# A change to a kernel

A Trainium2 kernel in raw Bass. Each change is traced through the code before it is run; then its result is given, and at the end why.

## The inputs

From the reference program:

~~~python
kernel_name = 'mk_metaformer_d1_conv_nchw128_8407f7'
_drawn_inputs = setup_inputs
def setup_inputs(seed: int = 0):
    np.random.seed(seed)
    _w = jnp.asarray
    def _rec_inputs():
        import jax
        import jax.numpy as jnp
        _gk = jax.random.key(seed)
        x = -8.268e-05 + 0.9999 * jax.random.normal(jax.random.fold_in(_gk, 1), (32, 128, 112, 112), jnp.float32)
        return x
    x = _rec_inputs()
    def _L0_conv_setup():
        import jax, jax.numpy as jnp
        import numpy as np
        from jax import lax
        STRIDE = (1, 1)
        PAD = ((1, 1), (1, 1))
        def ste_sign(x, alpha):
            q = jnp.sign(x)
            e = jnp.tanh(alpha * x)
            return lax.stop_gradient(q - e) + e
        def dwconv(x, w, channels):
            return lax.conv_general_dilated(x, w, window_strides=STRIDE, padding=PAD, dimension_numbers=('NCHW', 'OIHW', 'NCHW'), feature_group_count=channels)
        key = jax.random.key(seed)
        k1, k2 = jax.random.split(key)
        x = jax.random.normal(k1, (32, 128, 112, 112), dtype=jnp.float32)
        weight = jax.random.normal(k2, (128, 1, 3, 3), dtype=jnp.float32)
        alpha_x = jnp.ones((), dtype=jnp.float32)
        alpha_w = jnp.ones((), dtype=jnp.float32)
        return {'x': x, 'weight': weight, 'alpha_x': alpha_x, 'alpha_w': alpha_w}
    _L0_conv_all = _L0_conv_setup()
    _L0_conv_in = {k: v for k, v in _L0_conv_all.items() if k in ('weight', 'alpha_x', 'alpha_w', )}
    del _L0_conv_all
    def _L0_ffn_setup():
        import jax, jax.numpy as jnp
        import numpy as np
        BN_EPS = 1e-05
        key = jax.random.key(seed)
        k1, k2, k3 = jax.random.split(key, 3)
        B, T, I, H = (64, 2048, 128, 128)
        x = jax.random.normal(k1, (B, T, I), dtype=jnp.float32)
        W = jax.random.normal(k2, (H, I), dtype=jnp.float32) * (1.0 / np.sqrt(I))
        V = jnp.linalg.qr(jax.random.normal(k3, (H, H), dtype=jnp.float32))[0]
        gamma = jnp.ones((H,), dtype=jnp.float32)
        beta = jnp.zeros((H,), dtype=jnp.float32)
        return {'x': x, 'W': W, 'V': V, 'gamma': gamma, 'beta': beta}
    _L0_ffn_all = _L0_ffn_setup()
    _L0_ffn_in = {k: v for k, v in _L0_ffn_all.items() if k in ('W', 'V', 'gamma', 'beta', )}
    del _L0_ffn_all
    return {
        "x": x,
        "L0_conv_weight": _L0_conv_in["weight"],
        "L0_conv_alpha_x": _L0_conv_in["alpha_x"],
        "L0_conv_alpha_w": _L0_conv_in["alpha_w"],
        "L0_ffn_W": _L0_ffn_in["W"],
        "L0_ffn_V": _L0_ffn_in["V"],
        "L0_ffn_gamma": _L0_ffn_in["gamma"],
        "L0_ffn_beta": _L0_ffn_in["beta"],
    }
def setup_inputs(seed=0):
    import zlib
    import numpy as np
    out = dict(_drawn_inputs(seed))
    spreads = {'L0_ffn_gamma': (1.0, 0.6), 'L0_ffn_beta': (0.0, 2.0)}
    factors = {'L0_ffn_V': 2.853}
    for name, (base, spread) in spreads.items():
        noise = np.random.default_rng([zlib.crc32(name.encode()), seed]).standard_normal(out[name].shape)
        drawn = base * np.exp(spread * noise) if base else spread * noise
        out[name] = jnp.asarray(drawn.astype(out[name].dtype))
    for name, factor in factors.items():
        out[name] = (out[name] * factor).astype(out[name].dtype)
    return out
~~~

## The kernel

This version passes the check below. Parts that the changes do not touch are left out, as marked.

~~~python
from contextlib import ExitStack
import concourse.bass as bass
from concourse import mybir
F32 = mybir.dt.float32
F32R = mybir.dt.float32r
BF16 = mybir.dt.bfloat16
I32 = mybir.dt.int32
ACT = mybir.ActivationFunctionType
ALU = mybir.AluOpType
AX = mybir.AxisListType
NB, CH, HT, WD = 32, 128, 112, 112
TAPS = 3
CL, WR = 8, 16
# ... lines 14 to 27 stand in the diff
        return
    eng.wait_ge(sem, count)
def conv_phase(nc, x, weight, x2, stat2):
    with ExitStack() as ctx:
        def sb(name, shape, dt=F32):
            return ctx.enter_context(nc.sbuf_tensor(name, shape, dt))
        def ps(name, shape, dt=F32):
            return ctx.enter_context(nc.psum_tensor(name, shape, dt))
        def sem(name):
            return ctx.enter_context(nc.semaphore(name))
        X = sb("X", [128, XBUFS, CC, TN])
# ... lines 39 to 72 stand in the diff
        var1_eps = sem("var1_eps")
        xn_ready, hi_ready, sg_ready, lo_ready = sem("xn_ready"), sem("hi_ready"), sem("sg_ready"), sem("lo_ready")
        conv_done, d_ready, d_added = sem("conv_done"), sem("d_ready"), sem("d_added")
        sq2_ready, sq2_added, x2_ready = sem("sq2_ready"), sem("sq2_added"), sem("x2_ready")
        stat2_summed, stat2_ready, stat2_stored = sem("stat2_summed"), sem("stat2_ready"), sem("stat2_stored")
        block = ctx.enter_context(nc.Block())
        LOAD = 16 * CL * BG
        x_rows = x.rearrange("b (cl cc) h w -> b cl h cc w", cc=CC)
# ... lines 81 to 86 stand in the diff
                top, bottom = isinstance(q, int) and q == 0, isinstance(q, int) and q == BANDS - 1
                lo, hi = (1 if top else 0), (WR - 1 if bottom else WR)
                for cl in range(CL):
                    for b in range(BG):
                        dst = X[cl * WR + lo:cl * WR + hi, buf].rearrange("p c (b w) -> p c b w", b=BG)[:, :, b]
                        src = x_rows[bass.ds(g * BG + b, 1), cl]
                        sp.dma_start(dst, src[0, bass.ds(BR * q - 1 + lo, hi - lo)]).then_inc(x_loaded, 16)
            def store_tile(q, g, buf):
                for cl in range(CL):
                    for b in range(BG):
                        src = X[cl * WR + 1:cl * WR + 1 + BR, buf].rearrange("p c (b w) -> p c b w", b=BG)[:, :, b]
                        sp.dma_start(x2_rows[cl, bass.ds(q, 1), bass.ds(g * BG + b, 1)][0, 0], src).then_inc(x2_stored, 16)
            def store_stats(q, g):
                for s in range(2):
                    src = stat_out[1:1 + BR, s].rearrange("p (b w) -> p b w", b=BG)
                    sp.dma_start(stat2_rows[s, bass.ds(q, 1)][0, :, bass.ds(g * BG, BG)], src).then_inc(stat2_stored, 16)
            sp.wait_ge(x_cleared, 3)
            for cl in range(CL):
# ... lines 105 to 149 stand in the diff
            for dy in range(TAPS):
                pool.wait_ge(masks_ready, step)
                nc.gpsimd.affine_select(out=diag[:, dy], in_=diag[:, dy], compare_op=ALU.not_equal, fill=1.0,
                                        base=1 - dy, pattern=[[-1, 128]], channel_multiplier=1).then_inc(masks_ready, 1)
                step += 1
                for base, cm, pat in ((0, 1, [[-WR, CL], [0, WR]]), (WR - 1, -1, [[WR, CL], [0, WR]])):
                    pool.wait_ge(masks_ready, step)
                    nc.gpsimd.affine_select(out=diag[:, dy].rearrange("p (c r) -> p c r", r=WR),
                                            in_=diag[:, dy].rearrange("p (c r) -> p c r", r=WR),
                                            compare_op=ALU.is_ge, fill=0.0, base=base, pattern=pat,
                                            channel_multiplier=cm).then_inc(masks_ready, 1)
                    step += 1
                for ro in (0, WR - 1):
                    pool.wait_ge(masks_ready, step)
                    nc.gpsimd.memset(diag[:, dy].rearrange("p (c r) -> p c r", r=WR)[:, :, ro], 0.0).then_inc(masks_ready, 1)
                    step += 1
            nc.gpsimd.memset(same_row[:, :], 0.0).then_inc(masks_ready, 1)
            nc.gpsimd.memset(row_mask[:, :], 1.0).then_inc(masks_ready, 1)
            nc.gpsimd.memset(eps1[:, :], LN1_EPS).then_inc(masks_ready, 1)
            step += 3
            for k in range(1 - CL, CL):
                pool.wait_ge(masks_ready, step)
                nc.gpsimd.affine_select(out=same_row[:, :], in_=same_row[:, :], compare_op=ALU.not_equal, fill=1.0 / CH,
                                        base=k * WR, pattern=[[-1, 128]], channel_multiplier=1).then_inc(masks_ready, 1)
                step += 1
            for cl in range(CL):
                for q, r in ((0, 0), (BANDS - 1, WR - 1)):
                    pool.wait_ge(masks_ready, step)
                    nc.gpsimd.affine_select(out=row_mask[:, q:q + 1], in_=row_mask[:, q:q + 1], compare_op=ALU.not_equal,
                                            fill=0.0, base=-(cl * WR + r), pattern=[[0, 1]],
                                            channel_multiplier=1).then_inc(masks_ready, 1)
                    step += 1
            pool.wait_ge(masks_ready, step)
# ... lines 183 to 230 stand in the diff
            nc.scalar.activation(band_sg[:, :, :, :].rearrange("p c d m -> p (c d m)"),
# ... lines 232 to 308 stand in the diff
            for cc in range(CC):
                for dx in range(TAPS):
                    for dy in range(TAPS):
                        w1 = wcol[:, cc, dy * TAPS + dx:dy * TAPS + dx + 1]
                        if dy == 0:
                            i = nc.vector.tensor_scalar(full[:, cc, dx], diag[:, dy], w1, None, ALU.mult)
                        else:
                            dve.wait_ge(rstd_step, n)
                            i = nc.vector.scalar_tensor_tensor(full[:, cc, dx], diag[:, dy], w1, full[:, cc, dx],
                                                               ALU.mult, ALU.add)
                        i.then_inc(rstd_step, 1)
                        n += 1
            base = n
            dve.wait_ge(rstd_step, base)
            nc.vector.tensor_copy(band_hi[:, :, :, :].rearrange("p c d m -> p (c d m)"),
                                  full.rearrange("p c d m -> p (c d m)")).then_inc(full_ready, 1)
            dve.wait_ge(full_ready, 1)
            nc.vector.tensor_tensor(band_lo[:, :, :, :].rearrange("p c d m -> p (c d m)"),
                                    full.rearrange("p c d m -> p (c d m)"),
# ... lines 328 to 366 stand in the diff
                else:
# ... lines 368 to 468 stand in the diff
            tile(0, False, True, True)
            with pe.Fori(1, TILES - 2) as t:
                tile(pe.snap(t), True, True, True)
            tile(TILES - 2, True, True, False)
            tile(TILES - 1, True, False, False)
            sum_stats2(TILES - 1)
STEPS = 8
BLOCKS = WD // STEPS
QUAD = 4
IMG_GROUPS = 2
IMGS = NB // IMG_GROUPS
COLS = IMGS * BANDS
PARTS = 3
HALF = BLOCKS // 2
WINDOW_BUFS = 3
TOLERANCE = 2.0 ** -22
def rstd_phase(nc, stat2, rparts):
    with ExitStack() as ctx:
        def sb(name, shape, dt=F32):
            return ctx.enter_context(nc.sbuf_tensor(name, shape, dt))
        def sem(name):
            return ctx.enter_context(nc.semaphore(name))
        moments = sb("moments", [COLS, 2, IMG_GROUPS, BR, WD])
        rstd = sb("rstd", [COLS, IMG_GROUPS, BR, WD])
        work = sb("work", [COLS, IMG_GROUPS, BR, WD])
        ident = sb("ident_r", [128, 128])
        left = sb("left", [WD, BR * IMG_GROUPS, COLS])
        part = [sb(f"part{i}", [WD, BR * IMG_GROUPS, COLS], BF16) for i in range(PARTS)]
        per_bank = 512 // COLS
        banks = BR * IMG_GROUPS // per_bank
        turned = ctx.enter_context(nc.psum_tensor("turned", [WD, banks, per_bank, COLS], F32))
        loaded, ident_ready, squared, var_ready, seeded = (sem(n) for n in ("loaded", "ident_ready", "squared", "var_ready", "seeded"))
        step, rstd_ready, turned_ready, left_ready, parts_stored = (sem(n) for n in ("step", "rstd_done", "turned_ready", "left_ready", "parts_stored"))
        part_ready = sem("part_ready")
        block = ctx.enter_context(nc.Block())
        flat = lambda t: t.rearrange("p g r w -> p (g r w)")
        @block.sync
        def _(sp):
            src = stat2.rearrange("s r (g b) q w -> s g (b q) r w", g=IMG_GROUPS)
            for s in range(2):
                for g in range(IMG_GROUPS):
                    sp.dma_start(moments[:, s, g], src[s, g]).then_inc(loaded, 16)
            dst = rparts.rearrange("r g p j s c -> p (j s) (r g) c")
            for i in range(PARTS):
                sp.wait_ge(part_ready, 1 + i)
                sp.dma_start(dst[i], part[i][:, :, :]).then_inc(parts_stored, 16)
            sp.wait_ge(parts_stored, 16 * PARTS)
        @block.gpsimd
        def _(pool):
            nc.gpsimd.memset(ident[:, :], 0.0).then_inc(ident_ready, 1)
            pool.wait_ge(ident_ready, 1)
            nc.gpsimd.affine_select(out=ident[:, :], in_=ident[:, :], compare_op=ALU.not_equal, fill=1.0, base=0,
                                    pattern=[[-1, 128]], channel_multiplier=1).then_inc(ident_ready, 1)
        @block.scalar
        def _(act):
# ... lines 524 to 571 left out
    for part in range(PARTS):
# ... lines 573 to 576 left out
def statistics_phase(nc, x2, rparts, W, V, gamma, beta, wT, vT, bias_q):
    with ExitStack() as ctx:
        def sb(name, shape, dt=F32):
            return ctx.enter_context(nc.sbuf_tensor(name, shape, dt))
        def sem(name):
            return ctx.enter_context(nc.semaphore(name))
        quads = WD // QUAD
        total = BR * IMG_GROUPS * quads
        X = sb("X_stat", [128, IMG_GROUPS, COLS, WD])
        R = sb("R_stat", [128, IMG_GROUPS, BLOCKS, COLS], BF16)
# ... lines 587 to 646 left out
        def _(dve):
# ... lines 648 to 656 left out
            def body(row, g, j, first):
                for i in range(2):
# ... lines 659 to 663 left out
                    src = X[:, g, :, bass.ds(j * STEPS + i * QUAD, QUAD)].rearrange("p c s -> p s c")
# ... lines 665 to 717 left out
def scan_phase(nc, x2, rparts, wT, vT, bias_q, out):
    with ExitStack() as ctx:
        def sb(name, shape, dt=F32):
            return ctx.enter_context(nc.sbuf_tensor(name, shape, dt))
        def sem(name):
            return ctx.enter_context(nc.semaphore(name))
        X = sb("X_scan", [128, WINDOW_BUFS, COLS, WD])
        R = sb("R_scan", [128, WINDOW_BUFS, BLOCKS, COLS], BF16)
        T = sb("T_scan", [128, IMG_GROUPS, 2, QUAD, COLS])
        Y = sb("Y", [128, IMG_GROUPS, STEPS, COLS])
# ... lines 728 to 735 left out
        both = range(IMG_GROUPS)
# ... lines 737 to 757 left out
        def run_bodies(eng, u, parity, groups, then, body, before_last=None):
            def place(u, parity, g, b):
                window = (u + 1 - g) // 2
                return (IMG_GROUPS * window + g) % WINDOW_BUFS, (parity + 1 - g) % 2 * HALF + b
# ... lines 762 to 796 left out
        def one_by_one_sync(sp):
            src = x2.rearrange("c r b q w -> r q c b w")
            dst = out.rearrange("b c (q r) w -> q r c b w", r=BR)
            def row(n, q, r):
                before, through = sp.snap(n * 16 + 16), sp.snap((n + 1) * BLOCKS + 1)
# ... lines 802 to 821 left out
        def one_by_one_vector(dve):
            nc.vector.memset(y_seq[:, STEPS - 1], 0.0).then_inc(q_y, 1)
            nc.vector.memset(small[:, 3:4], 0.0).then_inc(q_added, 1)
            def body(m, n, q, j):
                part = x_row[:, :, bass.ds(j * STEPS, STEPS)]
# ... lines 827 to 850 left out
        def _(sp):
            sp.wait_ge(pick_ready, 1)
            for g in both:
                src, half = x2_win[BR - 1, g], WD // 2
# ... lines 855 to 860 left out
            def window_through(w, g, refill):
                held = (lambda v: v) if isinstance(w, int) else sp.snap
                buf = held((IMG_GROUPS * w + g) % WINDOW_BUFS)
# ... lines 864 to 866 left out
                if not isinstance(w, int) or w > 0:
                    for b in range(IMGS):
                        src = X[:, bass.ds(buf, 1), b * BANDS:(b + 1) * BANDS][:, 0]
# ... lines 870 to 923 left out
        def _(dve):
            def scale(g, m_next, place, i):
                buf, j = place
                wait(dve, spread_done[g], 2 * m_next + i + 1)
                src = X[:, buf, :, bass.ds(j * STEPS + i * QUAD, QUAD)].rearrange("p c s -> p s c")
                nc.vector.tensor_tensor(T[:, g, i], src, RB[:, g, i], ALU.mult).then_inc(scaled[g], 1)
            def add_states(g, m, place, i):
                buf, j = place
                wait(dve, y_ready[g], m * STEPS + (i + 1) * QUAD)
                part = X[:, buf, :, bass.ds(j * STEPS + i * QUAD, QUAD)]
# ... lines 934 to 941 left out
            def unit(u, parity, groups, then):
                run_bodies(dve, u, parity, groups, then, body, lambda: wait_window(dve, u, parity, then))
                if isinstance(u, int) and u < IMG_GROUPS:
                    last = Y[:, u, STEPS - 1]
# ... lines 946 to 974 left out
        def _(pe):
            def spread(g, place, i, half):
                buf, j = place
# ... lines 978 to 1016 left out
def build(nc, x, conv_weight, W, V, gamma, beta, out):
    x2 = nc.dram_tensor("x2", (CH, BR, NB, BANDS, WD), F32, kind="Internal").ap()
    stat2 = nc.dram_tensor("stat2", (2, BR, NB, BANDS, WD), F32, kind="Internal").ap()
# ... lines 1020 to 1024 left out
        bias = ctx.enter_context(nc.sbuf_tensor("bias", [128, 1], F32))
# ... lines 1026 to 1046 left out
~~~

## The check

Each version is built for the chip and then run in the instruction-level simulator with its race detector on. The run must end, and the outputs must be finite and agree with the reference within bounds. A version can fail by a data race, a semaphore race, a deadlock, NaN or inf, wrong values, a read of memory that it has not written, or a refusal by the build. The simulator fills memory that was never written with NaN and refuses most reads of bytes that still belong to an earlier tile.

## Change 1, to the kernel above

~~~diff
--- before.py
+++ after.py
@@ -14,14 +14,17 @@
 CC = CH // CL
 BR = WR - 2
 BANDS = HT // BR
-BG = 4
+BG = 2
 GROUPS = NB // BG
 TILES = BANDS * GROUPS
 TN = BG * WD
-PAIRS = CC // 2
+SC = 4
+SLOTS = CC // SC
+BC = 2
+BANKS = SC // BC
 PITCH = WD + 2
-LEAD = 1
-XBUFS = 3
+LEAD = 2
+XBUFS = 6
 LN1_EPS, LN2_EPS, BN_EPS = 1e-6, 1e-5, 1e-5
 def wait(eng, sem, count):
     if isinstance(count, int) and count <= 0:
@@ -39,34 +42,36 @@
         band_hi = sb("band_hi", [128, CC, TAPS, 128], F32R)
         band_lo = sb("band_lo", [128, CC, TAPS, 128], F32R)
         band_sg = sb("band_sg", [128, CC, TAPS, 128], F32R)
-        xn = sb("xn", [128, 2, 2, TN])
-        xn_hi = sb("xn_hi", [128, 2, 2, BG, PITCH], F32R)
-        xn_lo = sb("xn_lo", [128, 2, 2, BG, PITCH], F32R)
-        xn_sg = sb("xn_sg", [128, 2, 2, BG, PITCH], F32R)
-        acc_sq1 = sb("acc_sq1", [128, 2, TN])
-        acc_sq2 = sb("acc_sq2", [128, 2, TN])
-        acc_d = sb("acc_d", [128, 2, TN])
+        xn = sb("xn", [128, 2, SC, TN])
+        xn_hi = sb("xn_hi", [128, 2, SC, BG, PITCH], F32R)
+        xn_lo = sb("xn_lo", [128, 2, SC, BG, PITCH], F32R)
+        xn_sg = sb("xn_sg", [128, 2, SC, BG, PITCH], F32R)
+        acc_sq1 = sb("acc_sq1", [128, SC, TN])
+        acc_sq2 = sb("acc_sq2", [128, SC, TN])
+        acc_d = sb("acc_d", [128, SC, TN])
         mean1 = sb("mean1", [128, XBUFS, TN])
-        rstd1 = sb("rstd1", [128, TN])
+        rstd1 = sb("rstd1", [128, 2, TN])
+        guess = sb("guess", [128, TN])
         newton = sb("newton", [128, TN])
         stat_out = sb("stat_out", [WR, 2, TN])
         same_row = sb("same_row", [128, 128])
         masks = sb("masks", [128, BANDS + 1])
         row_mask = masks[:, 0:BANDS]
         eps1 = masks[:, BANDS:BANDS + 1]
-        conv = ps("conv", [128, 2, 512])
-        sq = ps("sq", [128, 2, 512])
-        sq2b = ps("sq2b", [128, 2, 512])
-        stats = ps("stats", [128, 2, 512])
-        full = X[:, 2].rearrange("p c n -> p (c n)")[:, 0:CC * TAPS * 128].rearrange(
-            "p (c d m) -> p c d m", c=CC, d=TAPS)
-        diag = X[:, 1].rearrange("p c n -> p (c n)")[:, 0:TAPS * 128].rearrange("p (d m) -> p d m", m=128)
-        wcol = X[:, 1].rearrange("p c n -> p (c n)")[:, TAPS * 128:TAPS * 128 + CC * TAPS * TAPS].rearrange(
-            "p (c k) -> p c k", c=CC)
+        conv = ps("conv", [128, BANKS, 512])
+        sq = ps("sq", [128, BANKS, 512])
+        sq2b = ps("sq2b", [128, BANKS, 512])
+        stats = ps("stats", [128, 2, 2, 256])
+        mean_sum, var_sum, stats2_sum = stats[:, 0, 0, 0:TN], stats[:, 1, 0, 0:TN], stats[:, :, 1, 0:TN]
+        spare = X[:, 2:XBUFS].rearrange("p x c n -> p (x c n)")
+        diag = spare[:, 0:TAPS * 128].rearrange("p (d m) -> p d m", m=128)
+        wcol = spare[:, TAPS * 128:TAPS * 128 + CC * TAPS * TAPS].rearrange("p (c k) -> p c k", c=CC)
+        full_at = CC * TN
+        full = spare[:, full_at:full_at + CC * TAPS * 128].rearrange("p (c d m) -> p c d m", c=CC, d=TAPS)
         x_loaded, x2_stored = sem("x_loaded"), sem("x2_stored")
         w_loaded, masks_ready, full_ready = sem("w_loaded"), sem("masks_ready"), sem("full_ready")
         band_ready, pads_zero = sem("band_ready"), sem("pads_zero")
-        x_cleared = sem("x_cleared")
+        x_cleared, tile_in = sem("x_cleared"), sem("tile_in")
         mean1_summed, mean1_ready = sem("mean1_summed"), sem("mean1_ready")
         centered, sq1_ready, sq1_added = sem("centered"), sem("sq1_ready"), sem("sq1_added")
         var1_summed, seed_ready, rstd_step, rstd_ready = sem("var1_summed"), sem("seed_ready"), sem("rstd_step"), sem("rstd_ready")
@@ -81,6 +86,19 @@
         x2_rows = x2.rearrange("(cl cc) r b q w -> cl q b r cc w", cc=CC)
         stat2_rows = stat2.rearrange("s r b q w -> s q r b w")
         flat = lambda t: t.rearrange("p a b -> p (a b)")
+        def lead_of(t, k, has_next, has_next2):
+            s = k + LEAD
+            if s < SLOTS:
+                return (t + 1, s) if has_next else None
+            return (t + 2, s - SLOTS) if has_next2 else None
+        def before(t, k, by, has_prev):
+            if k >= by:
+                return t, k - by
+            return (t - 1, SLOTS + k - by) if has_prev else None
+        def following(t, k, has_next):
+            if k + 1 < SLOTS:
+                return t, k + 1
+            return (t + 1, 0) if has_next else None
         @block.sync
         def _(sp):
             def load_tile(q, g, buf):
@@ -105,45 +123,52 @@
                 src = weight[cl * CC:(cl + 1) * CC].rearrange("c o i j -> o (c i j)")
                 sp.dma_start(wcol[cl * WR:(cl + 1) * WR].rearrange("p c k -> p (c k)"),
                              src.broadcast_to([WR, CC * TAPS * TAPS])).then_inc(w_loaded, 16)
-            load_tile(0, 0, 0)
-            sp.wait_ge(band_ready, 2)
-            sp.wait_ge(mean1_summed, 1)
-            load_tile(0, 1, 1)
-            sp.wait_ge(mean1_summed, 2)
-            load_tile(0, 2, 2)
+            for n in range(XBUFS - 1):
+                if n == 2:
+                    sp.wait_ge(band_ready, 2)
+                load_tile(0, n, n)
+                if n < XBUFS - 2:
+                    sp.wait_ge(x_loaded, (n + 1) * LOAD)
+                    sp.sem_inc(tile_in, 1)
             def wait_then_address(sem, count):
                 wait(sp, sem, count)
                 sp.wait_ge(band_ready, 2)
             def step(t, q, g, load_q, load_g):
                 def held(value):
                     return value if isinstance(value, int) else sp.snap(value)
-                buf = held(t % XBUFS)
-                x2_count, stat2_count = held((t + 1) * PAIRS), held(t + 1)
-                summed_count, stored_count = held(t + XBUFS), held((t + 1) * LOAD)
+                buf, load_buf = held(t % XBUFS), held((t + XBUFS - 1) % XBUFS)
+                x2_count, stat2_count = held((t + 1) * SLOTS), held(t + 1)
+                loaded_count, stored_count = held((t + XBUFS - 1) * LOAD), held(t * LOAD)
+                if not isinstance(t, int) or t + XBUFS - 1 <= TILES:
+                    wait(sp, x_loaded, loaded_count)
+                    sp.sem_inc(tile_in, 1)
+                wait_then_address(x2_stored, stored_count)
                 if load_q is not None:
-                    wait_then_address(mean1_summed, summed_count)
+                    load_tile(load_q, load_g, load_buf)
                 wait_then_address(x2_ready, x2_count)
                 store_tile(q, g, buf)
                 wait_then_address(stat2_ready, stat2_count)
                 store_stats(q, g)
-                if load_q is not None:
-                    wait_then_address(x2_stored, stored_count)
-                    load_tile(load_q, load_g, buf)
-            ahead = GROUPS - XBUFS
-            for t in range(ahead):
-                step(t, 0, t, 0, t + XBUFS)
-            with sp.Fori(ahead, TILES - GROUPS - XBUFS) as t:
+            def place(n):
+                return (n // GROUPS, n % GROUPS) if n < TILES else (None, None)
+            ahead = XBUFS - 1
+            peeled = GROUPS - ahead
+            for t in range(peeled):
+                step(t, 0, t, *place(t + ahead))
+            with sp.Fori(peeled, TILES - GROUPS - ahead) as t:
                 t = sp.snap(t)
-                step(t, t // GROUPS, t % GROUPS, (t + XBUFS) // GROUPS, (t + XBUFS) % GROUPS)
-            for t in range(TILES - GROUPS - XBUFS, TILES):
-                n = t + XBUFS
-                step(t, t // GROUPS, t % GROUPS, *((n // GROUPS, n % GROUPS) if n < TILES else (None, None)))
+                step(t, t // GROUPS, t % GROUPS, (t + ahead) // GROUPS, (t + ahead) % GROUPS)
+            with sp.Fori(TILES - GROUPS - ahead, TILES - ahead) as t:
+                t = sp.snap(t)
+                step(t, t // GROUPS, t % GROUPS, BANDS - 1, t - (TILES - GROUPS - ahead))
+            for t in range(TILES - ahead, TILES):
+                step(t, *place(t), None, None)
             sp.wait_ge(x2_stored, TILES * LOAD)
             sp.wait_ge(stat2_stored, TILES * 32)
         @block.gpsimd
         def _(pool):
-            nc.gpsimd.memset(X[:, 1], 0.0).then_inc(masks_ready, 1)
-            nc.gpsimd.memset(X[:, 2, CC - 3:CC], 0.0).then_inc(x_cleared, 1)
+            nc.gpsimd.memset(X[:, 2:4], 0.0).then_inc(masks_ready, 1)
+            nc.gpsimd.memset(X[:, 4:XBUFS], 0.0).then_inc(x_cleared, 1)
             pool.wait_ge(masks_ready, 1)
             nc.gpsimd.memset(newton[:, 0:1], 0.0).then_inc(x_cleared, 1)
             step = 1
@@ -183,48 +208,46 @@
             for ring in (xn_hi, xn_lo, xn_sg):
                 for side in (0, PITCH - 1):
                     nc.gpsimd.memset(ring[:, :, :, :, side].bitcast(F32), 0.0).then_inc(pads_zero, 1)
+            def mean_of(t):
+                return mean1[:, t % XBUFS].unsqueeze(1).broadcast_to([128, SC, TN])
             def center(t, k):
                 if k == 0:
                     wait(pool, mean1_ready, t + 1)
-                part = X[:, t % XBUFS, 2 * k:2 * k + 2]
-                nc.gpsimd.tensor_tensor(part, part, mean1[:, t % XBUFS].unsqueeze(1).broadcast_to([128, 2, TN]),
-                                        ALU.subtract).then_inc(centered, 1)
+                part = X[:, t % XBUFS, SC * k:SC * (k + 1)]
+                nc.gpsimd.tensor_tensor(part, part, mean_of(t), ALU.subtract).then_inc(centered, 1)
             def low_part(t, k):
-                n = t * PAIRS + k
+                n = t * SLOTS + k
                 wait(pool, hi_ready, n + 1)
-                wait(pool, conv_done, 2 * (n - 1))
-                nc.gpsimd.tensor_tensor(xn_lo[:, k % 2, :, :, 1:1 + WD], xn[:, k % 2].rearrange("p c (b w) -> p c b w", b=BG),
-                                        xn_hi[:, k % 2, :, :, 1:1 + WD].bitcast(F32), ALU.subtract).then_inc(lo_ready, 1)
+                wait(pool, conv_done, BANKS * (n - 1))
+                for c in range(SC):
+                    i = nc.gpsimd.tensor_tensor(xn_lo[:, k % 2, c, :, 1:1 + WD], xn[:, k % 2, c].rearrange("p (b w) -> p b w", b=BG),
+                                                xn_hi[:, k % 2, c, :, 1:1 + WD].bitcast(F32), ALU.subtract)
+                i.then_inc(lo_ready, 1)
             def add_mean(t, k):
-                n = t * PAIRS + k
+                n = t * SLOTS + k
                 wait(pool, d_added, n + 1)
                 wait(pool, sq2_ready, n + 1)
-                part = X[:, t % XBUFS, 2 * k:2 * k + 2]
-                nc.gpsimd.tensor_tensor(part, part, mean1[:, t % XBUFS].unsqueeze(1).broadcast_to([128, 2, TN]),
-                                        ALU.add).then_inc(x2_ready, 1)
+                part = X[:, t % XBUFS, SC * k:SC * (k + 1)]
+                nc.gpsimd.tensor_tensor(part, part, mean_of(t), ALU.add).then_inc(x2_ready, 1)
             def tile(t, has_prev, has_next, has_next2):
-                for k in range(PAIRS):
-                    s = k + LEAD
-                    if s < PAIRS:
-                        if has_next:
-                            center(t + 1, s)
-                    elif has_next2:
-                        center(t + 2, s - PAIRS)
-                    low_part(t, k)
-                    if k > 0:
-                        add_mean(t, k - 1)
-                    elif has_prev:
-                        add_mean(t - 1, PAIRS - 1)
-            for k in range(PAIRS):
+                for k in range(SLOTS):
+                    for work, at in ((low_part, following(t, k, has_next)),
+                                     (center, lead_of(t, k, has_next, has_next2)),
+                                     (add_mean, before(t, k, 2, has_prev))):
+                        if at is not None:
+                            work(*at)
+            for k in range(SLOTS):
                 center(0, k)
             for k in range(LEAD):
                 center(1, k)
+            low_part(0, 0)
             tile(0, False, True, True)
             with pool.Fori(1, TILES - 2) as t:
                 tile(pool.snap(t), True, True, True)
             tile(TILES - 2, True, True, False)
             tile(TILES - 1, True, False, False)
-            add_mean(TILES - 1, PAIRS - 1)
+            add_mean(TILES - 1, SLOTS - 2)
+            add_mean(TILES - 1, SLOTS - 1)
         @block.scalar
         def _(act):
             act.wait_ge(full_ready, 1)
@@ -232,77 +255,74 @@
                                  full.rearrange("p c d m -> p (c d m)"), ACT.Sign).then_inc(band_ready, 1)
             def copy_mean(t):
                 wait(act, mean1_summed, t + 1)
-                wait(act, x2_ready, (t - XBUFS + 1) * PAIRS)
-                nc.scalar.activation(mean1[:, t % XBUFS], stats[:, 0, 0:TN], ACT.Copy).then_inc(mean1_ready, 1)
+                wait(act, x2_ready, (t - 3) * SLOTS + 1)
+                nc.scalar.activation(mean1[:, t % XBUFS], mean_sum, ACT.Copy).then_inc(mean1_ready, 1)
             def square1(t, k):
-                n = t * PAIRS + k
+                n = t * SLOTS + k
                 wait(act, centered, n + 1)
                 wait(act, sq1_added, n)
-                nc.scalar.activation(sq[:, :, 0:TN], X[:, t % XBUFS, 2 * k:2 * k + 2], ACT.Square).then_inc(sq1_ready, 1)
+                nc.scalar.activation(sq[:, :, 0:BC * TN], X[:, t % XBUFS, SC * k:SC * (k + 1)].rearrange(
+                    "p (b c) n -> p b (c n)", b=BANKS), ACT.Square).then_inc(sq1_ready, 1)
             def seed(t):
                 wait(act, var1_summed, t + 1)
-                nc.scalar.activation(stats[:, 1, 0:TN], stats[:, 1, 0:TN], ACT.Identity, bias=eps1[:, 0:1]).then_inc(var1_eps, 1)
+                nc.scalar.activation(var_sum, var_sum, ACT.Identity, bias=eps1[:, 0:1]).then_inc(var1_eps, 1)
                 wait(act, var1_eps, t + 1)
-                wait(act, xn_ready, t * PAIRS)
-                nc.scalar.activation(rstd1[:, :], stats[:, 1, 0:TN], ACT.Abs_reciprocal_sqrt).then_inc(seed_ready, 1)
+                nc.scalar.activation(guess[:, :], var_sum, ACT.Abs_reciprocal_sqrt).then_inc(seed_ready, 1)
                 wait(act, seed_ready, 2 * t + 1)
-                nc.scalar.activation(newton[:, :], rstd1[:, :], ACT.Square).then_inc(seed_ready, 1)
-            def split(t, k):
-                n = t * PAIRS + k
+                nc.scalar.activation(newton[:, :], guess[:, :], ACT.Square).then_inc(seed_ready, 1)
+            def high_part(t, k):
+                n = t * SLOTS + k
                 wait(act, xn_ready, n + 1)
-                wait(act, conv_done, 2 * (n - 1))
-                src = xn[:, k % 2].rearrange("p c (b w) -> p c b w", b=BG)
-                for c in range(2):
-                    i = nc.scalar.activation(xn_hi[:, k % 2, c, :, 1:1 + WD], src[:, c], ACT.Copy)
+                wait(act, conv_done, BANKS * (n - 1))
+                for c in range(SC):
+                    i = nc.scalar.activation(xn_hi[:, k % 2, c, :, 1:1 + WD], xn[:, k % 2, c].rearrange("p (b w) -> p b w", b=BG), ACT.Copy)
                 i.then_inc(hi_ready, 1)
-                for c in range(2):
-                    i = nc.scalar.activation(xn_sg[:, k % 2, c, :, 1:1 + WD], src[:, c], ACT.Sign)
+            def signs(t, k):
+                for c in range(SC):
+                    i = nc.scalar.activation(xn_sg[:, k % 2, c, :, 1:1 + WD], xn[:, k % 2, c].rearrange("p (b w) -> p b w", b=BG), ACT.Sign)
                 i.then_inc(sg_ready, 1)
             def square2(t, k):
-                n = t * PAIRS + k
-                wait(act, d_ready, 2 * n + 2)
+                n = t * SLOTS + k
+                wait(act, d_ready, BANKS * (n + 1))
                 wait(act, sq2_added, n)
-                nc.scalar.activation(sq2b[:, :, 0:TN], X[:, t % XBUFS, 2 * k:2 * k + 2], ACT.Square).then_inc(sq2_ready, 1)
+                nc.scalar.activation(sq2b[:, :, 0:BC * TN], X[:, t % XBUFS, SC * k:SC * (k + 1)].rearrange(
+                    "p (b c) n -> p b (c n)", b=BANKS), ACT.Square).then_inc(sq2_ready, 1)
             def copy_stats(t):
                 wait(act, stat2_summed, t + 1)
                 wait(act, stat2_stored, 32 * t)
-                nc.scalar.activation(stat_out[:, :, :], stats[0:WR, :, 0:TN], ACT.Copy).then_inc(stat2_ready, 1)
+                nc.scalar.activation(stat_out[:, :, :], stats2_sum[0:WR], ACT.Copy).then_inc(stat2_ready, 1)
             def tile(t, has_prev, has_next, has_next2):
-                for k in range(PAIRS):
-                    s = k + LEAD
-                    split(t, k)
-                    if s < PAIRS:
-                        if has_next:
-                            square1(t + 1, s)
-                    elif has_next2:
-                        square1(t + 2, s - PAIRS)
-                    if k > 0:
-                        square2(t, k - 1)
-                    elif has_prev:
-                        square2(t - 1, PAIRS - 1)
-                    if k == 2 and has_prev:
+                for k in range(SLOTS):
+                    if k == 2 and has_next2:
+                        copy_mean(t + 2)
+                    for work, at in ((high_part, following(t, k, has_next)), (signs, following(t, k, has_next)),
+                                     (square1, lead_of(t, k, has_next, has_next2)),
+                                     (square2, before(t, k, 1, has_prev))):
+                        if at is not None:
+                            work(*at)
+                    if k == 1 and has_prev:
                         copy_stats(t - 1)
-                    if k == 6 and has_next2:
-                        copy_mean(t + 2)
-                    if k == 7 and has_next:
+                    if k == 2 and has_next:
                         seed(t + 1)
             copy_mean(0)
-            for k in range(PAIRS):
+            for k in range(SLOTS):
                 square1(0, k)
             copy_mean(1)
             seed(0)
             for k in range(LEAD):
                 square1(1, k)
+            high_part(0, 0)
+            signs(0, 0)
             tile(0, False, True, True)
             with act.Fori(1, TILES - 2) as t:
                 tile(act.snap(t), True, True, True)
             tile(TILES - 2, True, True, False)
             tile(TILES - 1, True, False, False)
-            square2(TILES - 1, PAIRS - 1)
+            square2(TILES - 1, SLOTS - 1)
             copy_stats(TILES - 1)
         @block.vector
         def _(dve):
-            nc.vector.memset(X[:, 0], 0.0).then_inc(x_cleared, 1)
+            nc.vector.memset(X[:, 0:2], 0.0).then_inc(x_cleared, 1)
             dve.wait_ge(w_loaded, 16 * CL)
             dve.wait_ge(masks_ready, 1 + 5 * TAPS)
             n = 0
@@ -328,39 +348,42 @@
                                     band_hi[:, :, :, :].rearrange("p c d m -> p (c d m)").bitcast(F32),
                                     ALU.subtract).then_inc(band_ready, 1)
             dve.wait_ge(masks_ready, 1 + 5 * TAPS + 3 + 2 * CL - 1 + 2 * CL)
+            def banks(tensor):
+                return tensor.rearrange("p (b c) n -> p b (c n)", b=BANKS)
             def add_square1(t, k):
-                n = t * PAIRS + k
+                n = t * SLOTS + k
                 wait(dve, sq1_ready, n + 1)
                 if k == 0:
                     wait(dve, var1_summed, t)
-                    nc.vector.tensor_copy(acc_sq1[:, :, :], sq[:, :, 0:TN]).then_inc(sq1_added, 1)
+                    nc.vector.tensor_copy(banks(acc_sq1[:, :, :]), sq[:, :, 0:BC * TN]).then_inc(sq1_added, 1)
                 else:
                     wait(dve, sq1_added, n)
-                    nc.vector.tensor_tensor(acc_sq1[:, :, :], acc_sq1[:, :, :], sq[:, :, 0:TN], ALU.add).then_inc(sq1_added, 1)
+                    nc.vector.tensor_tensor(banks(acc_sq1[:, :, :]), banks(acc_sq1[:, :, :]), sq[:, :, 0:BC * TN],
+                                            ALU.add).then_inc(sq1_added, 1)
             def finish_rstd(t, q):
                 wait(dve, seed_ready, 2 * t + 2)
-                nc.vector.tensor_tensor(newton[:, :], newton[:, :], stats[:, 1, 0:TN], ALU.mult).then_inc(rstd_step, 1)
+                nc.vector.tensor_tensor(newton[:, :], newton[:, :], var_sum, ALU.mult).then_inc(rstd_step, 1)
                 wait(dve, rstd_step, base + 2 * t + 1)
                 nc.vector.tensor_scalar(newton[:, :], newton[:, :], -0.5, 1.5, ALU.mult, ALU.add).then_inc(rstd_step, 1)
                 wait(dve, rstd_step, base + 2 * t + 2)
-                nc.vector.scalar_tensor_tensor(rstd1[:, :], rstd1[:, :], row_mask[:, bass.ds(q, 1)], newton[:, :],
+                nc.vector.scalar_tensor_tensor(rstd1[:, t % 2], guess[:, :], row_mask[:, bass.ds(q, 1)], newton[:, :],
                                                ALU.mult, ALU.mult).then_inc(rstd_ready, 1)
             def normalize(t, k):
-                n = t * PAIRS + k
+                n = t * SLOTS + k
                 wait(dve, rstd_ready, t + 1)
                 wait(dve, sg_ready, n - 1)
                 wait(dve, lo_ready, n - 1)
-                nc.vector.tensor_tensor(xn[:, k % 2], X[:, t % XBUFS, 2 * k:2 * k + 2],
-                                        rstd1[:, :].unsqueeze(1).broadcast_to([128, 2, TN]), ALU.mult).then_inc(xn_ready, 1)
-            def add_conv(t, k, c):
-                n = 2 * (t * PAIRS + k) + c
-                part = X[:, t % XBUFS, 2 * k + c]
+                nc.vector.tensor_tensor(xn[:, k % 2], X[:, t % XBUFS, SC * k:SC * (k + 1)],
+                                        rstd1[:, t % 2].unsqueeze(1).broadcast_to([128, SC, TN]), ALU.mult).then_inc(xn_ready, 1)
+            def add_conv(t, k, bank):
+                n = BANKS * (t * SLOTS + k) + bank
+                part = X[:, t % XBUFS, SC * k + BC * bank:SC * k + BC * (bank + 1)].rearrange("p c n -> p (c n)")
                 wait(dve, conv_done, n + 1)
-                nc.vector.tensor_tensor(part, part, conv[:, c, 0:TN], ALU.add).then_inc(d_ready, 1)
+                nc.vector.tensor_tensor(part, part, conv[:, bank, 0:BC * TN], ALU.add).then_inc(d_ready, 1)
             def sum_d(t, k):
-                n = t * PAIRS + k
-                part = X[:, t % XBUFS, 2 * k:2 * k + 2]
-                wait(dve, d_ready, 2 * n + 2)
+                n = t * SLOTS + k
+                part = X[:, t % XBUFS, SC * k:SC * (k + 1)]
+                wait(dve, d_ready, BANKS * (n + 1))
                 if k == 0:
                     wait(dve, stat2_summed, t)
                     nc.vector.tensor_scalar(acc_d[:, :, :], part, 1.0, None, ALU.mult).then_inc(d_added, 1)
@@ -368,101 +391,103 @@
                     wait(dve, d_added, n)
                     nc.vector.tensor_tensor(acc_d[:, :, :], acc_d[:, :, :], part, ALU.add).then_inc(d_added, 1)
             def add_square2(t, k):
-                n = t * PAIRS + k
+                n = t * SLOTS + k
                 wait(dve, sq2_ready, n + 1)
                 if k == 0:
-                    nc.vector.tensor_copy(acc_sq2[:, :, :], sq2b[:, :, 0:TN]).then_inc(sq2_added, 1)
+                    wait(dve, stat2_summed, t)
+                    nc.vector.tensor_copy(banks(acc_sq2[:, :, :]), sq2b[:, :, 0:BC * TN]).then_inc(sq2_added, 1)
                 else:
                     wait(dve, sq2_added, n)
-                    nc.vector.tensor_tensor(acc_sq2[:, :, :], acc_sq2[:, :, :], sq2b[:, :, 0:TN], ALU.add).then_inc(sq2_added, 1)
+                    nc.vector.tensor_tensor(banks(acc_sq2[:, :, :]), banks(acc_sq2[:, :, :]), sq2b[:, :, 0:BC * TN],
+                                            ALU.add).then_inc(sq2_added, 1)
             def tile(t, q_next, has_prev, has_next, has_next2):
-                for k in range(PAIRS):
-                    s = k + LEAD
-                    normalize(t, k)
-                    before = (t, k - 1) if k >= 1 else (t - 1, PAIRS - 1) if has_prev else None
-                    before2 = (t, k - 2) if k >= 2 else (t - 1, PAIRS + k - 2) if has_prev else None
-                    if before is not None:
-                        add_conv(*before, 0)
-                    if before2 is not None:
-                        add_square2(*before2)
-                    if s < PAIRS:
-                        if has_next:
-                            add_square1(t + 1, s)
-                    elif has_next2:
-                        add_square1(t + 2, s - PAIRS)
-                    if before is not None:
-                        add_conv(*before, 1)
-                        sum_d(*before)
-                if has_next:
-                    finish_rstd(t + 1, q_next)
-            for k in range(PAIRS):
+                for k in range(SLOTS):
+                    done = before(t, k, 1, has_prev)
+                    ahead, stat = following(t, k, has_next), lead_of(t, k, has_next, has_next2)
+                    if ahead is not None:
+                        normalize(*ahead)
+                    if done is not None:
+                        add_conv(*done, 0)
+                        add_conv(*done, 1)
+                    if stat is not None:
+                        add_square1(*stat)
+                    if done is not None:
+                        sum_d(*done)
+                        add_square2(*done)
+                    if k == 2 and has_next:
+                        finish_rstd(t + 1, q_next)
+            for k in range(SLOTS):
                 add_square1(0, k)
             finish_rstd(0, 0)
             for k in range(LEAD):
                 add_square1(1, k)
+            normalize(0, 0)
             tile(0, 0, False, True, True)
             with dve.Fori(1, TILES - 2) as t:
                 t = dve.snap(t)
                 tile(t, dve.snap((t + 1) // GROUPS), True, True, True)
             tile(TILES - 2, BANDS - 1, True, True, False)
             tile(TILES - 1, None, True, False, False)
-            for c in range(2):
-                add_conv(TILES - 1, PAIRS - 1, c)
-            sum_d(TILES - 1, PAIRS - 1)
-            add_square2(TILES - 1, PAIRS - 2)
-            add_square2(TILES - 1, PAIRS - 1)
+            for bank in range(BANKS):
+                add_conv(TILES - 1, SLOTS - 1, bank)
+            sum_d(TILES - 1, SLOTS - 1)
+            add_square2(TILES - 1, SLOTS - 1)
         @block.tensor
         def _(pe):
             pe.wait_ge(masks_ready, 1 + 5 * TAPS + 3 + 2 * CL - 1)
-            def sum_mean(t, first, last):
-                if first == 0:
-                    wait(pe, x_loaded, (t + 1) * LOAD)
-                    wait(pe, stat2_ready, t - 2)
-                for c in range(first, last):
-                    i = nc.tensor.matmul(stats[:, 0, 0:TN], same_row[:, :], X[:, t % XBUFS, c], start=c == 0, stop=c == CC - 1)
-                if last == CC:
+            def sum_mean(t, part):
+                if part == 0:
+                    wait(pe, tile_in, t + 1)
+                    wait(pe, mean1_ready, t)
+                for c in range(part * CC // 2, (part + 1) * CC // 2):
+                    i = nc.tensor.matmul(mean_sum, same_row[:, :], X[:, t % XBUFS, c], start=c == 0, stop=c == CC - 1)
+                if part == 1:
                     i.then_inc(mean1_summed, 1)
             def sum_var(t):
-                wait(pe, sq1_added, (t + 1) * PAIRS)
-                wait(pe, stat2_ready, t - 1)
-                for c in range(2):
-                    i = nc.tensor.matmul(stats[:, 1, 0:TN], same_row[:, :], acc_sq1[:, c], start=c == 0, stop=c == 1)
+                wait(pe, sq1_added, (t + 1) * SLOTS)
+                wait(pe, rstd_ready, t)
+                for c in range(SC):
+                    i = nc.tensor.matmul(var_sum, same_row[:, :], acc_sq1[:, c], start=c == 0, stop=c == SC - 1)
                 i.then_inc(var1_summed, 1)
             def sum_stats2(t):
-                wait(pe, sq2_added, (t + 1) * PAIRS)
-                wait(pe, d_added, (t + 1) * PAIRS)
-                wait(pe, mean1_ready, min(t + 3, TILES) if isinstance(t, int) else t + 3)
-                wait(pe, rstd_ready, min(t + 2, TILES) if isinstance(t, int) else t + 2)
-                for c in range(2):
-                    nc.tensor.matmul(stats[:, 0, 0:TN], same_row[:, :], acc_d[:, c], start=c == 0, stop=c == 1)
-                for c in range(2):
-                    i = nc.tensor.matmul(stats[:, 1, 0:TN], same_row[:, :], acc_sq2[:, c], start=c == 0, stop=c == 1)
+                wait(pe, sq2_added, (t + 1) * SLOTS)
+                wait(pe, d_added, (t + 1) * SLOTS)
+                wait(pe, stat2_ready, t)
+                for c in range(SC):
+                    nc.tensor.matmul(stats2_sum[:, 0], same_row[:, :], acc_d[:, c], start=c == 0, stop=c == SC - 1)
+                for c in range(SC):
+                    i = nc.tensor.matmul(stats2_sum[:, 1], same_row[:, :], acc_sq2[:, c], start=c == 0, stop=c == SC - 1)
                 i.then_inc(stat2_summed, 1)
             def convolve(t, k):
-                n = t * PAIRS + k
+                n = t * SLOTS + k
                 wait(pe, sg_ready, n + 1)
                 wait(pe, lo_ready, n + 1)
-                for c in range(2):
-                    wait(pe, d_ready, 2 * n + c - 1)
+                for c in range(SC):
+                    bank, at = c // BC, c % BC * TN
+                    if c % BC == 0:
+                        wait(pe, d_ready, BANKS * (n - 1) + bank + 1)
                     todo = [(m, ring, dx) for dx in range(TAPS)
                             for m, ring in ((band_sg, xn_hi), (band_sg, xn_lo), (band_hi, xn_sg), (band_lo, xn_sg))]
                     for j, (m, ring, dx) in enumerate(todo):
-                        i = nc.tensor.matmul(conv[:, c, 0:TN], m[:, 2 * k + c, dx], ring[:, k % 2, c, :, dx:dx + WD],
+                        i = nc.tensor.matmul(conv[:, bank, at:at + TN], m[:, SC * k + c, dx], ring[:, k % 2, c, :, dx:dx + WD],
                                              start=j == 0, stop=j == len(todo) - 1)
-                    i.then_inc(conv_done, 1)
+                    if c % BC == BC - 1:
+                        i.then_inc(conv_done, 1)
             def tile(t, has_prev, has_next, has_next2):
-                for k in range(PAIRS):
+                for k in range(SLOTS):
                     convolve(t, k)
-                    if k == 0 and has_prev:
+                    if k == 1 and has_prev:
                         sum_stats2(t - 1)
-                    if has_next2 and k in (4, 5):
-                        sum_mean(t + 2, (k - 4) * CC // 2, (k - 3) * CC // 2)
-                    if k == PAIRS - 1 - LEAD and has_next:
+                    if has_next2 and k == 0:
+                        sum_mean(t + 2, 0)
+                        sum_mean(t + 2, 1)
+                    if k == 1 and has_next:
                         sum_var(t + 1)
-            sum_mean(0, 0, CC)
-            sum_var(0)
-            pe.wait_ge(mean1_ready, 1)
-            sum_mean(1, 0, CC)
+            for t in range(2):
+                for part in range(2):
+                    sum_mean(t, part)
+                if t == 0:
+                    sum_var(0)
             pe.wait_ge(band_ready, 2)
             pe.wait_ge(full_ready, 1)
             pe.wait_ge(pads_zero, 6)
~~~

### Trace

1. The diff by hunk.
 - Constants: BG=2, so GROUPS=16, TILES=128, TN=224; SC=4, SLOTS=4, BC=2, BANKS=2, LEAD=2, XBUFS=6.
 - Buffers: `xn`, rings, `acc_*`, `mean1` reshaped; `rstd1` doubled by parity; `guess` new; `spare` over X slots 2-5 holds `diag`, `wcol`, `full`.
 - PSUM: `stats` becomes [128,2,2,256], holding `mean_sum`, `var_sum`, `stats2_sum`.
 - Helpers: `lead_of`, `before`, `following`.
 - Sync: new `tile_in`, loads five tiles ahead, four loop segments.
 - Pool, Scalar, Vector: work in slots of four channels, new order, and changed waits.
 - Tensor: `sum_mean`, `sum_var`, `sum_stats2` lose or change waits; `convolve` puts two channels in a bank.

2. Space. X is 6·16·224·4 = 86016 B, as 3·16·448·4 was. `xn`, rings, `acc_*`, `mean1` and `rstd1` keep their sizes; `guess` adds 896 B, `newton` loses 896 and `stat_out` 1792. PSUM: `conv`, `sq`, `sq2b` take two banks each, `stats` 2·2·256·4 = 4096 B is two more, so eight in all. Space is fine.

3. Setup region. `diag` and `wcol` take elements 0-527 of `spare`, and `full` takes 3584-9727 of 14336, so slots 2 to 4. Could `full` be written before the clear of slots 4-5? Vector waits `w_loaded, 16 * CL`, those DMAs follow `sp.wait_ge(x_cleared, 3)`, and that counts Vector's memset, `X[:, 4:XBUFS]` and `newton`, the last issued after `masks_ready` 1 covers slots 2-3. Every byte is cleared first. Loads into slot 2 onward wait `band_ready, 2`, after both readers of `full`. Closed.

4. Loads. LOAD = 16·8·2 = 256. Tiles 0-3 are each waited for exactly before the next load, `tile_in` = 4. Step 0 waits 5·256, raises it to 5, then loads tile 5 into slot 5. Step t waits (t+5)·256 with exactly that many issued. Step 123 waits 128·256 and makes `tile_in` 128; later steps skip. The loops cover 0-10, 11-106, 107-122 and 123-127; in the third, t=107 loads tile 112 = band 7, group 0. Slot (t+5)%6 = (t-1)%6 is reloaded after `x2_stored` t·256, all stores of tile t-1. No intermediate count is accepted. Closed.

5. Rings. At n, `high_part` and `low_part` wait `conv_done, BANKS * (n - 1)`, meaning slot n-2 is convolved, and k%2 repeats after two slots. `normalize` waits `sg_ready` and `lo_ready` of n-1, so the old `xn` readers are finished; signs follow high parts on Scalar. The four Pool subtractions increment on the last one; each Q7 core takes its share in order, and completion needs all eight cores. Closed.

6. Is there a cycle? At middle tile t: Vector normalizes (t,1), Scalar makes its high part and signs, Pool its low part, PE convolves (t,1). `square1(t+1,3)` on Scalar comes at k=1, Vector adds it at k=1, then PE `sum_var(t+1)` can run. `copy_mean(t+2)` at k=2 needs `sum_mean(t+2)` from PE k=0 and `x2_ready` (t-1)·4+1, which Pool gives in tile t-1 at k=2. `seed(t+1)` and `finish_rstd(t+1)` follow at k=2, before `normalize(t+1,0)` at k=3. In tile 0 the prologue supplies (1,0), (1,1) and `normalize(0,0)`; in tile 127 `following` and `lead_of` return None at the end. No cycle appears.

7. Small reuse. `guess` and `newton` are rewritten by `seed(t+1)` only after `var1_summed` t+2, whose producer waited `rstd_ready, t+1`. `acc_sq1` is reset after `var1_summed`, `acc_d` and `acc_sq2` after `stat2_summed`. `mean1` slot t%6 was last read by `add_mean(t-6,3)`; `x2_ready` (t-3)·4+1 exceeds (t-5)·4. Closed.

8. `convolve` places c=0 and c=1 in one bank as successive groups. The second `start` clears written bits, not data, and the first group is already complete; Vector reads after `conv_done`, and the refill waits `d_ready` for that bank. Closed.

9. Now the shared `stats` banks. Each [.,.,2,256] half is 2 KiB, one bank. Bank 0 holds `mean_sum` and `stats2_sum[:, 0]`; bank 1 holds `var_sum` and `stats2_sum[:, 1]`. The Trainium skill's page on PSUM says that two engines on one bank and 32-partition quadrant collide even at disjoint columns. Bank 0 first: `sum_mean(t+2)` waits `mean1_ready` t+2, from `copy_mean(t+1)`, which follows `copy_stats(t-2)` in Scalar's strict FIFO. `sum_stats2(t-1)` precedes `copy_mean(t+2)`, since Scalar runs `copy_stats(t-1)`, waiting `stat2_summed` t, earlier. Bank 0 is ordered.

10. Bank 1, against Vector: `sum_stats2(t-1)` waits `sq2_added` 4t, given by Vector in tile t after `finish_rstd(t)` in tile t-1. Ordered.

11. Bank 1, against `copy_stats`. PE in tile t at k=1 issues `sum_stats2(t - 1)` and then at once `sum_var(t + 1)`. The first ends with `stat2_summed` t, which releases Scalar's `copy_stats(t-1)`: `stats2_sum[0:WR]`, reading partitions 0-15 of both banks. Does `sum_var(t+1)` wait for that read? Its lines are `wait(pe, sq1_added, (t + 1) * SLOTS)` and `wait(pe, rstd_ready, t)`, with t+1 for t. For t=1: `sq1_added` 12 and `rstd_ready` 2. The old `wait(pe, stat2_ready, t - 1)` is gone.

12. Could those counts imply the read? `sq1_added` 12 needs `square1(2,3)`, issued by Scalar in tile 1 at k=1 before `square2(1,0)` and before `copy_stats(0)`. `rstd_ready` 2 comes from `finish_rstd(1)` in tile 0. Neither follows `copy_stats(0)`. So `stat2_summed` 1 lets Scalar read bank 1, quadrant 0, while PE writes `var_sum` in bank 1, quadrants 0-3. The same pair recurs for each t from 1 to 126. The bytes are disjoint; the bank and quadrant are not.

13. The remaining operands: `copy_stats` maps [16,2,224] to [16,2,224]; `sq` runs of 448 floats fit a bank; Pool touches no PSUM. Nothing else surfaces.

14. Forecast: values, counts and addresses hold. The dropped `stat2_ready` wait leaves PE's variance matmuls and Scalar's statistics copy unordered in `stats` bank 1, met first in tile 1. A bank conflict between engines is expected to be reported; the remaining doubt is whether disjoint columns of a bank are judged by bank or by byte.

Verdict before the run: it fails with a data race (chance of passing: 33 in 100).

### Result

The version failed with a data race.

~~~text
PsumBankConflict: PSUM bank conflict (core 0): Activation READ(stats) and the earlier PE WRITE(stats) both use PSUM bank 7, partitions 0-31, and nothing orders them: the earlier instruction is PE instruction #372 and engine Activation is only synchronized with PE instructions through #368.
Prior Instruction I-3727 :  PE Matmult out=[dt.float32@stats_set+512:[[1024, 128], [1, 224]]] in=[dt.float32@acc_sq1_set+672:[[896, 128], [1, 224]], dt.float32@same_row_set:[[128, 128], [1, 128]]] start_tensor_calc=False stop_tensor_calc=True tile_size=(128, 128) tile_position=(0, 0)  update:S[var1_summed]++1
Current Instruction I-2250 : ACT Activation wait:S[stat2_stored]>=R[Activation_tmp_2247] out=[dt.float32@stat_out_set:[[448, 16], [1, 448]]] in=[dt.float32@stats_set+256:[[1024, 16], [512, 2], [1, 224]], 0, 1, 0] func=ActivationFunctionType.Copy  update:S[stat2_ready]++1
~~~

## Trying a fix

Step 11 found this fault: Activation's read at `stats_set+256` is `copy_stats`, and PE instruction #372, reading `acc_sq1_set+672`, is the c=3 matmul of `sum_var`. They share PSUM bank 7, partitions 0-31. `sum_var(t)` has to wait again for `stat2_ready` t-1.

~~~diff
--- before.py
+++ after.py
@@ -447,4 +447,5 @@
                 wait(pe, sq1_added, (t + 1) * SLOTS)
                 wait(pe, rstd_ready, t)
+                wait(pe, stat2_ready, t - 1)
                 for c in range(SC):
                     i = nc.tensor.matmul(var_sum, same_row[:, :], acc_sq1[:, c], start=c == 0, stop=c == SC - 1)
~~~

In tile t, `sum_var(t + 1)` now follows `copy_stats(t - 1)`. That copy needs `sum_stats2(t - 1)` and `square2(t, 0)`, whose PE work precedes the wait, and stores up to tile t-2, so no cycle appears. Tiles 0 and 1 skip the wait. Bank 0 is already ordered through `mean1_ready` and `sq2_added`. The remaining risk is a second fault hidden behind this early stop, perhaps in the Pool increments or the loads. Chance of passing: 84 in 100.

The patched version passed the check.

The run ends and passes, so the check found no second fault behind the conflict; no chip run was made. The patch cures the fault. It gives up the overlap of `sum_var(t + 1)` with `copy_stats(t - 1)`, and later tensor work, `convolve(t, 2)` first, now queues behind that wait. In the forecast, "Tiles 0 and 1 skip the wait" holds for the argument of `sum_var`: loop tile 1 issues `sum_var(2)`, which waits for count 1.

## Why change 1 failed

The deciding rule, in the message and in the Trainium skill's PSUM page, goes by bank and 32-partition quadrant, disjoint columns included. Before the change, `wait(pe, stat2_ready, t - 1)` in `sum_var` kept the matmuls behind the statistics copy. The page measured collisions and mostly wrong reads when such streams overlap, so on a chip the statistics read could be wrong; the failing version was not run on one.

The trace in hindsight. Steps 11 and 12 decided it: the removed `stat2_ready` wait, then `sq1_added` 12 and `rstd_ready` 2 shown not to follow `copy_stats(0)`. Recounted, both hold, and 36 prologue matmuls, 212 in tile 0 and 112 in tile 1 before the statistics sums place the first report in tile 1, as forecast. One step is false in a detail: step 3, "after both readers of `full`"; once `full` is built, three instructions read it: the copy into `band_hi`, the Sign and the subtraction. The copy is still covered, because the other two wait `full_ready`. The first result settles the doubt of step 14: the checker judges by bank and partitions, not by byte. Step 6, no cycle, was not tested by the failing run, which stopped at the conflict; the patched version ran to the end even with one more wait.

To carry over. When a change packs several accumulators into one PSUM bank and drops waits because their columns no longer overlap, list every pair of engines touching that bank and quadrant, and check that the remaining waits, together with each engine's program order, order each pair in both directions.
